# A change to a kernel

A Trainium2 kernel in raw Bass. Each change is traced through the code before it is run; then its result is given, and at the end why.

## The inputs

From the reference program:

~~~python
kernel_name = 'mk_xattn_ffn_d1_seqx_r4_7411a9'
~~~

The reference program's inputs, by name, type and shape:

~~~text
x: float32 [2, 512, 256]
ctx_1024: float32 [2, 1024, 256]
L0_xattn_cos: float32 [1024, 32]
L0_xattn_sin: float32 [1024, 32]
L0_xattn_ln_lat_g: float32 [256]
L0_xattn_ln_lat_b: float32 [256]
L0_xattn_ln_ctx_g: float32 [256]
L0_xattn_ln_ctx_b: float32 [256]
L0_xattn_Wq: float32 [256, 1024]
L0_xattn_Wkv: float32 [256, 2048]
L0_xattn_Wo: float32 [1024, 256]
L0_xattn_bo: float32 [256]
L0_ffn_wg: float32 [256, 8]
L0_ffn_W: float32 [8, 256, 256]
L0_ffn_b: float32 [8, 256]
~~~

## The kernel

This version passes the check below. Parts that the changes do not touch are left out, as marked.

~~~python
import concourse.bass as bass
from concourse import mybir
from concourse.alu_op_type import AluOpType as ALU
from contextlib import ExitStack
import math
FP32 = mybir.dt.float32
FP32R = mybir.dt.float32r
BF16 = mybir.dt.bfloat16
ACT = mybir.ActivationFunctionType
AX = mybir.AxisListType
PART = 128
BANK = 512
HEADS, DHEAD = 16, 64
EPS = 1e-5
CLIP = 11.0
SCALE = DHEAD ** -0.5
E_MIN, E_MAX = math.exp(-CLIP), math.exp(CLIP)
def xattn_moe_kernel(nc, x, ctx_1024, cos, sin, lat_g, lat_b, ctx_g, ctx_b, Wq, Wkv, Wo, bo, wg, W, b, out):
    BATCH, N, DIM = x.shape
    S = ctx_1024.shape[1]
    E = wg.shape[1]
    INNER = HEADS * DHEAD
    KT = DIM // PART
    NT = BATCH * N // PART
    NTB = N // PART
    ST = S // PART
    STA = BATCH * ST
    PAIRS = HEADS // 2
    PW = 2 * DHEAD
    PIECES = ST // 2
    CAP = BATCH * N // E
    assert BATCH == 2 and N == BANK and PW == PART and DIM == 256 and ST == 8
    x_v = x.rearrange("b (t p) d -> p (b t) d", p=PART)
    out_v = out.rearrange("b (t p) d -> p (b t) d", p=PART)
    ctx_v = ctx_1024.rearrange("b (t p) d -> p (b t) d", p=PART)
    cos_v = cos.rearrange("(t p) f -> p t f", p=PART)
    sin_v = sin.rearrange("(t p) f -> p t f", p=PART)
    Wq_v = Wq.rearrange("(k p) n -> p k n", p=PART)
    Wkv_v = Wkv.rearrange("(k p) (c n) -> p k c n", p=PART, c=2)
    Wo_v = Wo.rearrange("(r p) n -> p r n", p=PART)
    wg_v = wg.rearrange("(k p) e -> p k e", p=PART)
    W_v = W.rearrange("e (t p) h -> p (e t) h", p=PART)
    es = ExitStack()
    with es:
        def sb(name, shape, dt=FP32):
            return es.enter_context(nc.sbuf_tensor(name, shape, dt))
        def over(name, shape, place, dt=FP32):
            return nc.alloc_sbuf_tensor_at(name, shape, dt, offset=place)
        def sem(name):
            return es.enter_context(nc.semaphore(name))
        x_sb = sb("x_sb", [PART, NT, DIM])
        ctx_space = -(-nc.sbuf_base // 32) * 32
        ctxT_h = sb("ctxT_h", [PART, KT, STA * PART], FP32R)
        ctxT_l = sb("ctxT_l", [PART, KT, STA * PART], FP32R)
        x_space = -(-nc.sbuf_base // 32) * 32
        xT_h = sb("xT_h", [PART, KT, BATCH * N], FP32R)
        xT_l = sb("xT_l", [PART, KT, BATCH * N], FP32R)
        k_space = -(-nc.sbuf_base // 32) * 32
        k_stack = sb("k_stack", [PART, BATCH, 2, S], FP32R)
        q_high = sb("q_high", [PART, BATCH, 2, N], FP32R)
        q_low = sb("q_low", [PART, BATCH, 2, N], FP32R)
        v_space = -(-nc.sbuf_base // 32) * 32
        v_sb = sb("v_sb", [PART, BATCH, ST, PW])
        P_SLOTS = 4
        probs_space = -(-nc.sbuf_base // 32) * 32
        probs = sb("probs", [PART, P_SLOTS, 2, N])
        psum_acc = sb("psum_acc", [PART, BATCH, 2 * N])
        cosT = sb("cosT", [PART, ST, 2, 2, DHEAD // 2])
        sinT = sb("sinT", [PART, ST, 2, 2, DHEAD // 2])
        w_raw = sb("w_raw", [PART, KT, 3, PW])
        wkv_h = sb("wkv_h", [PART, KT, 2, PW], FP32R)
        wkv_l = sb("wkv_l", [PART, KT, 2, PW], FP32R)
        wq_h = sb("wq_h", [PART, KT, PW], FP32R)
        wq_l = sb("wq_l", [PART, KT, PW], FP32R)
        rope_a = sb("rope_a", [PART, 2, 2 * PW])
        rope_b = sb("rope_b", [PART, 2, 2 * PW])
        k_rot = sb("k_rot", [PART, 2, 2 * PW])
        kt_full = sb("kt_full", [PART, 2, BANK])
        o_raw = sb("o_raw", [PART, BATCH, N])
        den_sb = sb("den_sb", [64, BATCH, N])
        den_t = sb("den_t", [PART, BATCH, 8])
        rden_t = sb("rden_t", [PART, BATCH, 8])
        rden_b = sb("rden_b", [PART, BATCH, N])
        attn_T = sb("attn_T", [PART, PAIRS, BATCH * N])
        wo_sb = sb("wo_sb", [PART, PAIRS, DIM])
        ident = sb("ident", [PART, PART])
        ones = sb("ones", [PART, 32])
        lng = sb("lng", [PART, 4, KT])
        bo_b = sb("bo_b", [PART, DIM])
        wg_sb = sb("wg_sb", [PART, KT, E])
        b_sb = sb("b_sb", [E, DIM])
        GR = NTB + ST
        bn = sb("bn", [PART, GR, 6])
        mv = sb("mv", [PART, GR, 2])
        var = sb("var", [PART, GR])
        std = sb("std", [PART, GR])
        rs_a = sb("rs_a", [PART, GR])
        rs_b = sb("rs_b", [PART, GR])
        rstd = sb("rstd", [PART, GR])
        ones_b = sb("ones_b", [PART, PART], BF16)
        upper_b = sb("upper_b", [PART, PART], BF16)
        rank_w = sb("rank_w", [PART, E])
        logit = sb("logit", [PART, NT, E])
        lmax = sb("lmax", [PART, NT])
        shifted = sb("shifted", [PART, NT, E])
        expd = sb("expd", [PART, NT, E])
        esum = sb("esum", [PART, NT])
        gate = sb("gate", [PART, NT])
        first = sb("first", [PART, NT, E])
        fmax = sb("fmax", [PART, NT])
        mask = sb("mask", [PART, NT, E])
        mask_b = sb("mask_b", [PART, NT, E], BF16)
        weight = sb("weight", [PART, NT, E])
        ctx_n = attn_T[:, 0:4, :].rearrange("p a (t d) -> p (a t) d", d=DIM)
        x_n = probs[:, :, :, :].rearrange("p a h (t d) -> p (a h t) d", d=DIM)[:, 0:NT, :]
        full = psum_acc[:, :, :].rearrange("p b (c n) -> p (b c) n", n=BANK)
        w_bytes, tile_bytes = 4 * KT * E * DIM, 4 * NT * DIM
        WT_h = over("WT_h", [PART, KT, E, DIM], ctx_space, FP32R)
        WT_l = over("WT_l", [PART, KT, E, DIM], ctx_space + w_bytes, FP32R)
        W_nat = over("W_nat", [PART, E * KT, DIM], x_space)
        weight_T = over("weight_T", [E, NT * PART], x_space)
        x_1 = over("x_1", [PART, NT, DIM], k_space)
        x_1n = over("x_1n", [PART, NT, DIM], k_space + tile_bytes)
        x_1T = over("x_1T", [PART, KT, NT * PART], k_space + 2 * tile_bytes)
        acc = over("acc", [PART, NT, DIM], k_space + 3 * tile_bytes)
        x_1Th = over("x_1Th", [PART, KT, NT * PART], v_space, FP32R)
        x_1Tl = over("x_1Tl", [PART, KT, NT * PART], probs_space, FP32R)
        acc_odd = over("acc_odd", [PART, 2, DIM], probs_space + tile_bytes)
        psum = es.enter_context(nc.psum_tensor("psum", [PART, 8, BANK], FP32))
        scores = [psum[:, 0:2, :], psum[:, 2:4, :]]
        PROJ = (4, 5)
        o_ps = psum[:, 6, :]
        den_ps = psum[:, 7, :]
        scratch = nc.dram_tensor("rden_scratch", [BATCH, 2 * N], FP32, kind="Internal").ap()
        x_loaded = [sem(f"x_loaded_{half}") for half in range(BATCH)]
        ctx_loaded = [sem(f"ctx_loaded_{half}") for half in range(BATCH)]
        consts_loaded = sem("consts_loaded")
        cs_loaded, tail_loaded, consts_made = sem("cs_loaded"), sem("tail_loaded"), sem("consts_made")
        dve_step = sem("dve_step")
        pool_step = sem("pool_step")
        var_ready, std_ready = sem("var_ready"), sem("std_ready")
        ctx_normed, x_normed = sem("ctx_normed"), sem("x_normed")
        rstd_ready, turned_low_last = sem("rstd_ready"), sem("turned_low_last")
        turned, turned_full, turned_high, turned_low = sem("turned"), sem("turned_full"), sem("turned_high"), sem("turned_low")
        W_turned, W_high, W_low, W_loaded = sem("W_turned"), sem("W_high"), sem("W_low"), sem("W_loaded")
        w_loaded, w_high, w_split = sem("w_loaded"), sem("w_high"), sem("w_split")
        kv_done, kt_done, q_done, q_spread = sem("kv_done"), sem("kt_done"), sem("q_done"), sem("q_spread")
        v_copied, kt_copied, q_copied, q_split = sem("v_copied"), sem("kt_copied"), sem("q_copied"), sem("q_split")
        rope_terms, k_summed, k_high, k_low = sem("rope_terms"), sem("k_summed"), sem("k_high"), sem("k_low")
        s_done, exp_done, clipped, summed = sem("s_done"), sem("exp_done"), sem("clipped"), sem("summed")
        av_done, o_copied, den_done, den_copied = sem("av_done"), sem("o_copied"), sem("den_done"), sem("den_copied")
        den_turned, rden_made, rden_stored = sem("den_turned"), sem("rden_made"), sem("rden_stored")
        rden_spread, heads_normed = sem("rden_spread"), sem("heads_normed")
        bias_added = sem("bias_added")
        wo_part_done, wo_part_added = sem("wo_part_done"), sem("wo_part_added")
        wo_done, x1_made, x1n_made = sem("wo_done"), sem("x1_made"), sem("x1n_made")
        x1_turned, x1T_copied, x1T_high, x1T_low = sem("x1_turned"), sem("x1T_copied"), sem("x1T_high"), sem("x1T_low")
        logits_done = sem("logits_done")
        shifted_made, expd_made, mask_made = sem("shifted_made"), sem("expd_made"), sem("mask_made")
        ranks_done, weight_made, weight_turned = sem("ranks_done"), sem("weight_made"), sem("weight_turned")
        weightT_copied, bias_done, tile_made = sem("weightT_copied"), sem("bias_done"), sem("tile_made")
        ffn_done, ffn_added, out_stored = sem("ffn_done"), sem("ffn_added"), sem("out_stored")
        UNITS = 2 * PAIRS
        last_unit = UNITS - 1
        TURNS = KT * (ST // 4 + 1)
        CTX_TURNS = KT * (ST // 4)
        assert CTX_TURNS == PIECES
        TURN_BANKS = (0, 1, 2, 3, 6, 7)
        def above_zero(value):
            return not isinstance(value, int) or value > 0
        def turn_group(half, g):
            t4, k = divmod(g, KT)
            if t4 < ST // 4:
                t0 = half * ST + 4 * t4
                cols = slice(t0 * PART, (t0 + 4) * PART)
                return ctx_n, t0, k, ctxT_h[:, k, cols], ctxT_l[:, k, cols], 2
            t0 = half * NTB
            cols = slice(t0 * PART, (t0 + 4) * PART)
            return x_n, t0, k, xT_h[:, k, cols], xT_l[:, k, cols], 0
        def head_rows(h):
            return slice(h * DHEAD, (h + 1) * DHEAD)
        def kv_bank(p):
            return 0 if p == 0 else 1
        block = es.enter_context(nc.Block())
        @block.sync
        def _(sp):
            for half in range(BATCH):
                sp.dma_start(x_sb[:, half * NTB:(half + 1) * NTB, :], x_v[:, half * NTB:(half + 1) * NTB, :]).then_inc(x_loaded[half], 16)
                for h in range(2 * half, 2 * half + 2):
                    sp.dma_start(ctx_n[:, 4 * h:4 * h + 4, :], ctx_v[:, 4 * h:4 * h + 4, :]).then_inc(ctx_loaded[half], 16)
            def count(value):
                return value if isinstance(value, int) else sp.snap(sp.to_reg(value))
            sp.dma_start(w_raw[:, :, 0, :], Wq_v[:, :, 0:PW]).then_inc(w_loaded, 16)
            for c in range(2):
                sp.dma_start(w_raw[:, :, 1 + c, :], Wkv_v[:, :, c, 0:PW]).then_inc(w_loaded, 16)
            for h in range(2):
                sp.dma_start(cosT[:, :, h, 0, :], cos_v).then_inc(cs_loaded, 16)
                sp.dma_start(cosT[:, :, h, 1, :], cos_v).then_inc(cs_loaded, 16)
                sp.dma_start(sinT[:, :, h, 0, :], sin_v).then_inc(cs_loaded, 16)
                sp.dma_start(sinT[:, :, h, 1, :], sin_v).then_inc(cs_loaded, 16)
            sp.dma_start(wo_sb[:, :, :], Wo_v).then_inc(tail_loaded, 16)
            sp.dma_start(wg_sb[:, :, :], wg_v).then_inc(tail_loaded, 16)
            sp.dma_start(b_sb[:, :], b).then_inc(tail_loaded, 16)
            def sum_counts(u):
                return count(u - 1), count(u + 1), count(16 * (u + 1))
            def spread_sums(counts, b_):
                before, done, stored = counts
                sp.wait_ge(den_copied, done)
                for h in range(2):
                    sp.dma_start(den_t[64 * h:64 * h + 64, b_, :], den_sb[32 * h:32 * h + 1, b_, :]).then_inc(den_turned, 16)
                sp.wait_ge(rden_made, done)
                sp.dma_start(scratch[b_, :].rearrange("(p c) -> p c", c=8), rden_t[:, b_, :]).then_inc(rden_stored, 16)
                sp.wait_ge(rden_stored, stored)
                if above_zero(before):
                    sp.wait_ge(heads_normed, before)
                for h in range(2):
                    sp.dma_start(rden_b[64 * h:64 * h + 64, b_, :],
                                 scratch[b_:b_ + 1, h * N:(h + 1) * N].broadcast_to([64, N])).then_inc(rden_spread, 16)
            def spread_queries(done, bw):
                for parts, written in ((q_high, q_copied), (q_low, q_split)):
                    sp.wait_ge(written, done)
                    for h in range(2):
                        sp.dma_start(parts[(1 - h) * DHEAD:(2 - h) * DHEAD, bw, h, :].bitcast(FP32),
                                     parts[h * DHEAD:(h + 1) * DHEAD, bw, h, :].bitcast(FP32)).then_inc(q_spread, 16)
            def iteration(i, first=False):
                if not first:
                    sums_1 = sum_counts(2 * i - 1)
                queries_1 = count(4 * i + 4)
                sums_0 = sum_counts(2 * i)
                queries_0 = count(4 * i + 6)
                cols = bass.ds(count((i + 1) * PW), PW)
                sp.dma_start(w_raw[:, :, 0, :], Wq_v[:, :, cols]).then_inc(w_loaded, 16)
                for c in range(2):
                    sp.dma_start(w_raw[:, :, 1 + c, :], Wkv_v[:, :, c, cols]).then_inc(w_loaded, 16)
                spread_queries(queries_1, 1)
                if not first:
                    spread_sums(sums_1, 1)
                spread_queries(queries_0, 0)
                spread_sums(sums_0, 0)
            spread_queries(2, 0)
            iteration(0, first=True)
            with sp.Fori(1, PAIRS - 1) as i:
                iteration(i)
            spread_queries(2 * UNITS, 1)
            sp.dma_start(W_nat[:, :, :], W_v).then_inc(W_loaded, 16)
            spread_sums(sum_counts(last_unit - 2), 1)
            spread_sums(sum_counts(last_unit - 1), 0)
            spread_sums(sum_counts(last_unit), 1)
            for t in range(1, NT, 2):
                sp.wait_ge(tile_made, t + 1)
                sp.dma_start(out_v[:, t - 1:t + 1, :], acc[:, t - 1:t + 1, :]).then_inc(out_stored, 16)
            sp.wait_ge(out_stored, 16 * (NT // 2))
        @block.gpsimd
        def _(pool):
            steps = [0]
            def then(ins):
                steps[0] += 1
                ins.then_inc(pool_step, 1)
                pool.wait_ge(pool_step, steps[0])
            then(nc.gpsimd.memset(ident[:, :], 0.0))
            nc.gpsimd.affine_select(out=ident[:, :], in_=ident[:, :], compare_op=ALU.not_equal, fill=1.0, base=0,
                                    pattern=[[-1, PART]], channel_multiplier=1).then_inc(consts_made, 1)
            nc.gpsimd.memset(ones[:, :], 1.0).then_inc(consts_made, 1)
            with nc.allow_non_contiguous_dma(reason="256 values each"):
                for n, v in enumerate((lat_g, lat_b, ctx_g, ctx_b)):
                    pool.dma_start(lng[:, n, :], v.rearrange("(k p) -> p k", p=PART)).then_inc(consts_loaded, 16)
            pool.dma_start(bo_b[:, :], bo.rearrange("(o n) -> o n", o=1).broadcast_to([PART, DIM])).then_inc(consts_loaded, 16)
            one = ones[:, 0:1].unsqueeze(2).unsqueeze(3)
            def split_pair(i):
                pool.wait_ge(w_loaded, 48 * (i + 1))
                if above_zero(i):
                    pool.wait_ge(q_done, 2 * i)
                nc.gpsimd.tensor_tensor(wq_h[:, :, :], w_raw[:, :, 0, :], ones[:, 0:1].unsqueeze(2).broadcast_to([PART, KT, PW]),
                                        ALU.mult).then_inc(w_high, 1)
# ... lines 275 to 284 left out
            def low_keys(w, bw, half):
                pool.wait_ge(k_high, 4 * w + 2 * half + 2)
                cols = slice(half * BANK, (half + 1) * BANK)
                for h in range(2):
                    nc.gpsimd.tensor_tensor(k_stack[head_rows(1 - h), bw, h, cols], kt_full[head_rows(h), half, :],
                                            k_stack[head_rows(h), bw, h, cols].bitcast(FP32), ALU.subtract).then_inc(k_low, 1)
                    pool.wait_ge(k_low, 4 * w + 2 * half + h + 1)
            def iteration(i):
                split_pair(i + 1)
                pool.wait_ge(w_split, 2 * (i + 2))
                for half in range(2):
                    low_keys(2 * i + 1, 1, half)
                for half in range(2):
                    low_keys(2 * i + 2, 0, half)
            def low_turned(half, g):
                _, _, _, high, low, _ = turn_group(half, g)
                n = half * TURNS + g
                pool.wait_ge(turned_high, n + 1)
                nc.gpsimd.tensor_tensor(low, full[:, n % 4, :], high.bitcast(FP32), ALU.subtract).then_inc(turned_low, 1)
# ... lines 304 to 314 left out
            for half in range(2):
# ... lines 316 to 318 left out
                low_keys(0, 0, half)
            pool.wait_ge(x_normed, 2 * BATCH)
            pool.wait_ge(consts_loaded, 80)
            for t in range(NT):
                last = nc.gpsimd.tensor_tensor(x_sb[:, t, :], x_sb[:, t, :], bo_b[:, :], ALU.add)
            last.then_inc(bias_added, 1)
# ... lines 325 to 331 left out
        def _(act):
            def inverse_roots(n, sl):
                act.wait_ge(var_ready, n)
                nc.scalar.activation(std[:, sl], var[:, sl], ACT.Sqrt).then_inc(std_ready, 1)
            def scale_turned(half, g):
                _, _, k, high, _, c = turn_group(half, g)
                n = half * TURNS + g
                act.wait_ge(turned, n + 1)
                if n >= 4:
                    act.wait_ge(turned_low, n - 3)
                nc.scalar.activation(full[:, n % 4, :], psum[:, TURN_BANKS[g], :], ACT.Identity, scale=lng[:, c, k:k + 1],
                                     bias=lng[:, c + 1, k:k + 1]).then_inc(turned_full, 1)
                act.wait_ge(turned_full, n + 1)
                nc.scalar.copy(high, full[:, n % 4, :]).then_inc(turned_high, 1)
            def high_W(g):
                ep, k = divmod(g, KT)
                act.wait_ge(W_turned, g + 1)
                nc.scalar.copy(WT_h[:, k, 2 * ep:2 * ep + 2, :],
                               psum[:, g % 4, :].rearrange("p (e f) -> p e f", e=2)).then_inc(W_high, 1)
            def copy_v(w, bw, p):
                act.wait_ge(kv_done, PIECES * w + p + 1)
                nc.scalar.copy(v_sb[:, bw, 2 * p:2 * p + 2, :],
                               psum[:, PROJ[kv_bank(p)], 2 * PW:4 * PW].rearrange("p (t n) -> p t n", t=2)).then_inc(v_copied, 1)
            def copy_kt(w, bw, half):
                act.wait_ge(kt_done, PIECES * w + 2 * half + 2)
                if above_zero(w):
                    act.wait_ge(k_low, 4 * w + 2 * half - 2)
                nc.scalar.copy(kt_full[:, half, :], psum[:, PROJ[0], :]).then_inc(kt_copied, 1)
                act.wait_ge(kt_copied, 2 * w + half + 1)
                for h in range(2):
                    nc.scalar.copy(k_stack[head_rows(h), bw, h, half * BANK:(half + 1) * BANK],
                                   kt_full[head_rows(h), half, :]).then_inc(k_high, 1)
            def copy_q(w, bw):
                act.wait_ge(q_done, w + 1)
                for h in range(2):
                    rows = head_rows(h)
                    nc.scalar.copy(q_high[rows, bw, h, :], psum[rows, PROJ[1], :]).then_inc(q_copied, 1)
            def copy_o(u, b_):
                act.wait_ge(av_done, ST * (u + 1))
                if above_zero(u - 1):
                    act.wait_ge(heads_normed, u - 1)
                nc.scalar.copy(o_raw[:, b_, :], o_ps).then_inc(o_copied, 1)
            def copy_den(u, b_):
                act.wait_ge(den_done, u + 1)
                if above_zero(u - 1):
                    act.wait_ge(den_turned, 32 * (u - 1))
                nc.scalar.copy(den_sb[:, b_, :], den_ps[0:64, :]).then_inc(den_copied, 1)
            def unit(u, b_, before=True, after=True):
                w, bw = u + 1, 1 - b_
                for j in range(ST):
                    c = ST * u + j
                    act.wait_ge(s_done, c + 1)
                    if above_zero(c - P_SLOTS + 1):
                        act.wait_ge(av_done, c - P_SLOTS + 1)
                        jp = (j - P_SLOTS) % ST
                        act.wait_ge(summed, (ST - 1) * (u if j >= P_SLOTS else u - 1) + max(jp, 1))
                    nc.scalar.activation(probs[:, j % P_SLOTS, :, :], scores[j % 2], ACT.Exp, scale=SCALE).then_inc(exp_done, 1)
                    if before and j == 1:
                        copy_o(u - 1, bw)
# ... lines 391 to 417 left out
            for g in range(CTX_TURNS, TURNS):
                scale_turned(1, g)
            unit(0, 0, before=False)
            unit(1, 1)
            with act.Fori(1, PAIRS - 1) as i:
                unit(2 * i, 0)
                unit(2 * i + 1, 1)
            unit(last_unit - 1, 0)
            unit(last_unit, 1, after=False)
            copy_o(last_unit, 1)
            copy_den(last_unit, 1)
            def roots_x1(g):
                inverse_roots(5 + g, slice(g * NTB, (g + 1) * NTB))
            def copy_x1T(g):
                cols = slice(g * N, (g + 1) * N)
                for k in range(KT):
                    act.wait_ge(x1_turned, KT * g + k + 1)
                    nc.scalar.copy(x_1T[:, k, cols], psum[:, 4 + 2 * g + k, :]).then_inc(x1T_copied, 1)
                for k in range(KT):
                    act.wait_ge(x1T_copied, KT * g + k + 1)
                    nc.scalar.copy(x_1Th[:, k, cols], x_1T[:, k, cols]).then_inc(x1T_high, 1)
            def exp_logits(g):
                ts = slice(g * NTB, (g + 1) * NTB)
                act.wait_ge(shifted_made, g + 1)
                nc.scalar.activation(expd[:, ts, :], shifted[:, ts, :], ACT.Exp).then_inc(expd_made, 1)
            def copy_weightT(g):
                act.wait_ge(weight_turned, g + 1)
                nc.scalar.copy(weight_T[:, g * N:(g + 1) * N], psum[0:E, 4 + 2 * g, :]).then_inc(weightT_copied, 1)
# ... lines 446 to 458 left out
        def _(dve):
            steps = [0]
            def then(ins):
                steps[0] += 1
                ins.then_inc(dve_step, 1)
                dve.wait_ge(dve_step, steps[0])
            def inverse_std(sl, ready):
                dve.wait_ge(std_ready, ready)
                then(nc.vector.reciprocal(rs_a[:, sl], std[:, sl]))
                then(nc.vector.tensor_tensor(rs_b[:, sl], rs_a[:, sl], rs_a[:, sl], ALU.mult))
                then(nc.vector.tensor_tensor(rs_b[:, sl], rs_b[:, sl], var[:, sl], ALU.mult))
                then(nc.vector.tensor_scalar(rs_b[:, sl], rs_b[:, sl], -0.5, 1.5, ALU.mult, ALU.add))
                nc.vector.tensor_tensor(rstd[:, sl], rs_a[:, sl], rs_b[:, sl], ALU.mult).then_inc(rstd_ready, 1)
                dve.wait_ge(rstd_ready, ready)
            def stats(tiles, at):
                for t in range(tiles.shape[1]):
                    last = nc.vector.bn_stats(bn[:, at + t, :], tiles[:, t, :])
                then(last)
                for t in range(tiles.shape[1]):
                    last = nc.vector.bn_aggr(mv[:, at + t, :], bn[:, at + t, :])
                then(last)
            def add_eps(sl):
                nc.vector.tensor_scalar(var[:, sl], mv[:, sl, 1], EPS, None, ALU.add).then_inc(var_ready, 1)
            def normalise(dst, src, t, at):
                return nc.vector.tensor_scalar(dst[:, t, :], src[:, t, :], mv[:, at + t, 0:1], rstd[:, at + t:at + t + 1],
                                               ALU.subtract, ALU.mult)
            def x_stats(half):
                dve.wait_ge(x_loaded[half], 16)
                stats(x_sb[:, half * NTB:(half + 1) * NTB, :], 0)
            def ctx_stats(half):
                dve.wait_ge(ctx_loaded[half], 32)
                stats(ctx_n[:, half * ST:(half + 1) * ST, :], NTB)
                add_eps(slice(0, GR))
            def normalise_rows(half):
                x0, c0 = half * NTB, half * ST
                inverse_std(slice(0, GR), 2 * half + 1)
                for t in range(NTB):
                    last = normalise(x_n, x_sb, x0 + t, -x0)
                then(last)
                for t in range(ST):
                    normalise(ctx_n, ctx_n, c0 + t, NTB - c0).then_inc(ctx_normed, 1)
            def stats_again(half):
                x0 = half * NTB
                stats(x_n[:, x0:x0 + NTB, :], 0)
                add_eps(slice(0, NTB))
            def normalise_x_again(half):
                x0 = half * NTB
                inverse_std(slice(0, NTB), 2 * half + 2)
                for t in range(NTB):
                    last = normalise(x_n, x_n, x0 + t, -x0)
                last.then_inc(x_normed, 2)
            def low_turned(half, g):
                _, _, _, high, low, _ = turn_group(half, g)
                n = half * TURNS + g
                dve.wait_ge(turned_high, n + 1)
                nc.vector.tensor_tensor(low, full[:, n % 4, :], high.bitcast(FP32), ALU.subtract).then_inc(turned_low_last, 1)
            def rope(w, p):
                t = PIECES * w + p
                src = psum[:, PROJ[kv_bank(p)], 0:2 * PW].rearrange("p (a f c) -> p a f c", f=2, c=DHEAD // 2)
                cosv = cosT[:, 2 * p:2 * p + 2, :, :, :].rearrange("p t h f c -> p (t h) f c")
                sinv = sinT[:, 2 * p:2 * p + 2, :, :, :].rearrange("p t h f c -> p (t h) f c")
                a, bb, kr = rope_a[:, p % 2, :], rope_b[:, p % 2, :], k_rot[:, p % 2, :]
                a4 = a.rearrange("p (a f c) -> p a f c", f=2, c=DHEAD // 2)
                b4 = bb.rearrange("p (a f c) -> p a f c", f=2, c=DHEAD // 2)
                dve.wait_ge(v_copied, t + 1)
                nc.vector.tensor_tensor(a4, src, cosv, ALU.mult).then_inc(rope_terms, 1)
                nc.vector.tensor_tensor(b4, src[:, :, ::-1, :], sinv, ALU.mult).then_inc(rope_terms, 1)
                dve.wait_ge(rope_terms, 2 * (t + 1))
                if above_zero(t - 1):
                    dve.wait_ge(kt_done, t - 1)
                nc.vector.tensor_tensor(kr, a, bb, ALU.add).then_inc(k_summed, 1)
            def split_q(w, bw):
                dve.wait_ge(q_copied, 2 * (w + 1))
                for h in range(2):
                    rows = head_rows(h)
                    nc.vector.tensor_tensor(q_low[rows, bw, h, :], psum[rows, PROJ[1], :], q_high[rows, bw, h, :].bitcast(FP32),
                                            ALU.subtract).then_inc(q_split, 1)
            def invert_sums(u, b_):
                dve.wait_ge(den_turned, 32 * (u + 1))
                if above_zero(u - 1):
                    dve.wait_ge(rden_stored, 16 * (u - 1))
                nc.vector.reciprocal(rden_t[:, b_, :], den_t[:, b_, :]).then_inc(rden_made, 1)
            def norm_heads(i, u, b_):
                dve.wait_ge(rden_spread, 32 * (u + 1))
                dve.wait_ge(o_copied, u + 1)
                dst = attn_T[:, bass.ds(i, 1), b_ * N:(b_ + 1) * N].rearrange("p o n -> p (o n)")
                nc.vector.tensor_tensor(dst, o_raw[:, b_, :], rden_b[:, b_, :], ALU.mult).then_inc(heads_normed, 1)
            def add_part(t):
                dve.wait_ge(wo_part_done, t - t % 2 + 2)
                nc.vector.tensor_tensor(x_sb[:, t, :], psum[:, 4 + t // 2, (t % 2) * DIM:(t % 2 + 1) * DIM],
                                        x_sb[:, t, :], ALU.add).then_inc(wo_part_added, 1)
            def unit(i, u, b_, before=1, after=True):
                w, bw = u + 1, 1 - b_
                for j in range(ST):
                    c = ST * u + j
                    chunk = probs[:, j % P_SLOTS, :, :].rearrange("p h n -> p (h n)")
                    dve.wait_ge(exp_done, c + 1)
                    nc.vector.tensor_scalar(chunk, chunk, E_MIN, E_MAX, ALU.max, ALU.min).then_inc(clipped, 1)
                    if j >= 1:
                        dve.wait_ge(clipped, c + 1)
                        if j == 1 and before >= 2:
                            dve.wait_ge(den_done, u - 1)
                        if j >= 2:
                            dve.wait_ge(summed, (ST - 1) * u + j - 1)
                        prev = probs[:, 0, :, :].rearrange("p h n -> p (h n)") if j == 1 else psum_acc[:, b_, :]
                        nc.vector.tensor_tensor(psum_acc[:, b_, :], prev, chunk, ALU.add).then_inc(summed, 1)
                    if j == 1 and before >= 2:
                        norm_heads(i - 1, u - 2, b_)
                    if not after and 5 <= j < 7:
                        add_part(j - 5)
                    if after and j == 0:
                        split_q(w, bw)
                    if after and j < PIECES:
                        rope(w, j)
                    if j == 4 and before >= 1:
                        invert_sums(u - 1, bw)
            x_stats(0)
            ctx_stats(0)
            normalise_rows(0)
            stats_again(0)
            normalise_x_again(0)
            x_stats(1)
            ctx_stats(1)
            normalise_rows(1)
            dve.wait_ge(cs_loaded, 128)
            then(nc.vector.tensor_scalar(sinT[:, :, :, 0, :], sinT[:, :, :, 0, :], -1.0, None, ALU.mult))
# ... lines 585 to 598 left out
            unit(PAIRS - 1, last_unit - 1, 0, before=2)
            unit(PAIRS - 1, last_unit, 1, before=2, after=False)
            norm_heads(PAIRS - 1, last_unit - 1, 0)
            add_part(2)
            add_part(3)
            def slices(g):
                return slice(g * NTB, (g + 1) * NTB), range(g * NTB, (g + 1) * NTB)
            def x1_stats(g):
                ts, tiles = slices(g)
                for t in tiles:
                    dve.wait_ge(wo_done, t - t % 2 + 2)
                    nc.vector.tensor_tensor(x_1[:, t, :], psum[:, 4 + t // 2, (t % 2) * DIM:(t % 2 + 1) * DIM],
                                            x_sb[:, t, :], ALU.add).then_inc(x1_made, 1)
                dve.wait_ge(x1_made, (g + 1) * NTB)
                stats(x_1[:, ts, :], g * NTB)
                add_eps(ts)
            def x1_normalise(g):
                ts, tiles = slices(g)
                inverse_std(ts, 5 + g)
                for t in tiles:
                    normalise(x_1n, x_1, t, 0).then_inc(x1n_made, 1)
            def low_W(g):
                ep, k = divmod(g, KT)
                dve.wait_ge(W_high, g + 1)
                nc.vector.tensor_tensor(WT_l[:, k, 2 * ep:2 * ep + 2, :], psum[:, g % 4, :].rearrange("p (e f) -> p e f", e=2),
                                        WT_h[:, k, 2 * ep:2 * ep + 2, :].bitcast(FP32), ALU.subtract).then_inc(W_low, 1)
            def low_x1T(g):
                cols = slice(g * N, (g + 1) * N)
                for k in range(KT):
                    dve.wait_ge(x1T_high, KT * g + k + 1)
                    nc.vector.tensor_tensor(x_1Tl[:, k, cols], x_1T[:, k, cols], x_1Th[:, k, cols].bitcast(FP32),
                                            ALU.subtract).then_inc(x1T_low, 1)
            def choose(g):
# ... lines 632 to 649 left out
            def weigh_tokens(g):
                ts, _ = slices(g)
                dve.wait_ge(ranks_done, g + 1)
                then(nc.vector.scalar_tensor_tensor(out=weight[:, ts, :],
                                                    in0=psum[:, 5 + 2 * g, 0:NTB * E].rearrange("p (t e) -> p t e", e=E),
                                                    scalar=float(CAP), in1=mask[:, ts, :], op0=ALU.is_lt, op1=ALU.mult))
                nc.vector.tensor_tensor(weight[:, ts, :], weight[:, ts, :], gate[:, ts].unsqueeze(2).broadcast_to([PART, NTB, E]),
                                        ALU.mult).then_inc(weight_made, 1)
                dve.wait_ge(weight_made, g + 1)
            def add_experts(t):
                odd = acc_odd[:, t % 2, :]
                for e in range(E):
                    out_e = psum[:, e // 2, (e % 2) * DIM:(e % 2 + 1) * DIM]
                    w_e = weight[:, t, e:e + 1]
                    dve.wait_ge(ffn_done, (t * E + e) // 2 + 1)
# ... lines 665 to 674 left out
            def add_bias(t):
                dve.wait_ge(bias_done, t - t % 2 + 2)
                nc.vector.tensor_tensor(acc[:, t, :], psum[:, 4 + t // 2, (t % 2) * DIM:(t % 2 + 1) * DIM],
                                        acc[:, t, :], ALU.add).then_inc(tile_made, 1)
            dve.wait_ge(bias_added, 1)
# ... lines 680 to 703 left out
            for t in range(NTB):
                add_bias(t)
            for t in range(NTB, NT):
                add_experts(t)
                if t > NTB:
                    add_bias(t - 1)
            add_bias(NT - 1)
        @block.tensor
        def _(pe):
            def turn_rows(half, g):
                src, t0, k, _, _, _ = turn_group(half, g)
                if src is ctx_n:
                    pe.wait_ge(ctx_normed, t0 + 4)
                else:
                    pe.wait_ge(x_normed, 2 * (half + 1))
                if half:
                    pe.wait_ge(turned_full, g + 1)
                for n in range(4):
                    last = nc.tensor.transpose(psum[:, TURN_BANKS[g], n * PART:(n + 1) * PART],
                                               src[:, t0 + n, k * PART:(k + 1) * PART], ident[:, :])
                last.then_inc(turned, 1)
            def project_kv(w, bw, p):
                if p == 0:
                    if above_zero(w):
                        pe.wait_ge(kt_copied, 2 * w)
                elif p == 1:
                    pe.wait_ge(q_split, 2 * (w + 1))
                else:
                    pe.wait_ge(rope_terms, 2 * (PIECES * w + p))
                bank = psum[:, PROJ[kv_bank(p)], :].rearrange("p (c t n) -> p c t n", c=2, t=2)
                for t in range(2):
                    cols = slice((bw * ST + 2 * p + t) * PART, (bw * ST + 2 * p + t + 1) * PART)
                    terms = [(a, w_) for k in range(KT) for a, w_ in
                             ((ctxT_h[:, k, cols], wkv_h[:, k, :, :]), (ctxT_h[:, k, cols], wkv_l[:, k, :, :]),
                              (ctxT_l[:, k, cols], wkv_h[:, k, :, :]))]
                    for n, (a, w_) in enumerate(terms):
                        last = nc.tensor.matmul(bank[:, :, t, :], a, w_, start=(n == 0), stop=(n == len(terms) - 1))
                last.then_inc(kv_done, 1)
            def turn_keys(w, p):
                pe.wait_ge(k_summed, PIECES * w + p + 1)
                if p == 2:
                    pe.wait_ge(kt_copied, 2 * w + 1)
                for t in range(2):
                    cols = slice((2 * (p % 2) + t) * PART, (2 * (p % 2) + t + 1) * PART)
                    last = nc.tensor.transpose(psum[:, PROJ[0], cols], k_rot[:, p % 2, t * PW:(t + 1) * PW], ident[:, :])
                last.then_inc(kt_done, 1)
            def project_q(i, w, bw):
                pe.wait_ge(w_split, 2 * (i + 1))
                if above_zero(w):
                    pe.wait_ge(rope_terms, 2 * PIECES * w)
                cols = slice(bw * N, (bw + 1) * N)
                terms = [(w_, a) for k in range(KT) for w_, a in
                         ((wq_h[:, k, :], xT_h[:, k, cols]), (wq_h[:, k, :], xT_l[:, k, cols]),
                          (wq_l[:, k, :], xT_h[:, k, cols]))]
                for n, (w_, a) in enumerate(terms):
                    last = nc.tensor.matmul(psum[:, PROJ[1], :], w_, a, start=(n == 0), stop=(n == len(terms) - 1))
                last.then_inc(q_done, 1)
            def score(u, b_, j):
                c = ST * u + j
                if j == 0:
                    pe.wait_ge(k_low, 4 * u + 2)
                    pe.wait_ge(q_split, 2 * (u + 1))
                    pe.wait_ge(q_spread, 64 * (u + 1))
                if j == ST // 2:
                    pe.wait_ge(k_low, 4 * u + 4)
                if above_zero(c - 1):
                    pe.wait_ge(exp_done, c - 1)
                for h in range(2):
                    keys = k_stack[:, b_, h, j * PART:(j + 1) * PART]
                    nc.tensor.matmul(scores[j % 2][:, h, :], keys, q_high[:, b_, h, :], start=True, stop=False)
                    last = nc.tensor.matmul(scores[j % 2][:, h, :], keys, q_low[:, b_, h, :], start=False, stop=True)
                last.then_inc(s_done, 1)
            def weigh_values(u, b_, j):
                if j == 0:
                    pe.wait_ge(v_copied, PIECES * (u + 1))
                    if above_zero(u):
                        pe.wait_ge(o_copied, u)
                pe.wait_ge(clipped, ST * u + j + 1)
                for h in range(2):
                    last = nc.tensor.matmul(o_ps[64 * h:64 * h + 64, :], v_sb[:, b_, j, h * DHEAD:(h + 1) * DHEAD],
                                            probs[:, j % P_SLOTS, h, :], start=(j == 0), stop=(j == ST - 1))
                last.then_inc(av_done, 1)
            def sum_probs(u, b_):
                pe.wait_ge(summed, (ST - 1) * (u + 1))
                if above_zero(u):
                    pe.wait_ge(den_copied, u)
                for h in range(2):
                    last = nc.tensor.matmul(den_ps[32 * h:32 * h + 32, :], ones[:, :], psum_acc[:, b_, h * N:(h + 1) * N],
                                            start=True, stop=True)
                last.then_inc(den_done, 1)
            def turn_W(g):
                ep, k = divmod(g, KT)
                if g == 0:
                    pe.wait_ge(exp_done, ST * UNITS)
                    pe.wait_ge(W_loaded, 16)
                if g >= 4:
                    pe.wait_ge(W_low, g - 3)
                for n in range(4):
                    last = nc.tensor.transpose(psum[:, g % 4, n * PART:(n + 1) * PART],
                                               W_nat[:, 4 * ep + n, k * PART:(k + 1) * PART], ident[:, :])
                last.then_inc(W_turned, 1)
            def out_half(t):
                return psum[:, 4 + t // 2, (t % 2) * DIM:(t % 2 + 1) * DIM]
            def wo_part(t, pairs=range(PAIRS - 1)):
                for r in pairs:
                    last = nc.tensor.matmul(out_half(t), attn_T[:, r, t * PART:(t + 1) * PART], wo_sb[:, r, :],
                                            start=(r == 0), stop=(r == PAIRS - 2))
                if r == PAIRS - 2:
                    last.then_inc(wo_part_done, 1)
            def wo_last(g):
                pe.wait_ge(heads_normed, last_unit + g)
                pe.wait_ge(wo_part_added, (g + 1) * NTB)
                for t in range(g * NTB, (g + 1) * NTB):
                    nc.tensor.matmul(out_half(t), attn_T[:, PAIRS - 1, t * PART:(t + 1) * PART], wo_sb[:, PAIRS - 1, :],
                                     start=True, stop=True).then_inc(wo_done, 1)
            def unit(i, u, b_, before=True, after=True):
                w, bw, iw = u + 1, 1 - b_, i + b_
                if not after:
                    pe.wait_ge(tail_loaded, 48)
                    pe.wait_ge(heads_normed, last_unit - 2)
                    pe.wait_ge(kt_copied, 2 * UNITS)
# ... lines 825 to 866 left out
            pe.wait_ge(turned_low_last, TURNS - CTX_TURNS)
            unit(0, 0, 0, before=False)
            unit(0, 1, 1)
            with pe.Fori(1, PAIRS - 1) as i:
                unit(i, 2 * i, 0)
                unit(i, 2 * i + 1, 1)
            unit(PAIRS - 1, last_unit - 1, 0)
            unit(PAIRS - 1, last_unit, 1, after=False)
            weigh_values(last_unit, 1, ST - 1)
            sum_probs(last_unit, 1)
            def turn_x1(g):
                for k in range(KT):
                    for n in range(NTB):
                        t = g * NTB + n
                        pe.wait_ge(x1n_made, t + 1)
                        last = nc.tensor.transpose(psum[:, 4 + 2 * g + k, n * PART:(n + 1) * PART],
                                                   x_1n[:, t, k * PART:(k + 1) * PART], ident[:, :])
                    last.then_inc(x1_turned, 1)
            def gate_logits(g):
                pe.wait_ge(x1T_copied, KT * (g + 1))
                for n in range(NTB):
                    t = g * NTB + n
                    for k in range(KT):
                        last = nc.tensor.matmul(psum[:, 4 + 2 * g, n * E:(n + 1) * E], x_1T[:, k, t * PART:(t + 1) * PART],
                                                wg_sb[:, k, :], start=(k == 0), stop=(k == KT - 1))
                last.then_inc(logits_done, 1)
            def experts(t):
# ... lines 894 to 896 left out
                for ep in range(E // 2):
# ... lines 898 to 902 left out
                    terms = [(a, w_) for k in range(KT) for a, w_ in
                             ((x_1Th[:, k, cols], WT_h[:, k, pair, :]), (x_1Th[:, k, cols], WT_l[:, k, pair, :]),
                              (x_1Tl[:, k, cols], WT_h[:, k, pair, :]))]
                    for n, (a, w_) in enumerate(terms):
                        last = nc.tensor.matmul(psum[:, ep, :], a, w_.rearrange("p e f -> p (e f)"),
                                                start=(n == 0), stop=(n == len(terms) - 1))
                    last.then_inc(ffn_done, 1)
            def ranks(g):
                pe.wait_ge(consts_made, 5)
                pe.wait_ge(mask_made, g + 1)
                for n in range(NTB):
                    t = g * NTB + n
                    for t2 in range(t + 1):
                        last = nc.tensor.matmul(psum[:, 5 + 2 * g, n * E:(n + 1) * E], (upper_b if t2 == t else ones_b)[:, :],
                                                mask_b[:, t2, :], start=(t2 == 0), stop=(t2 == t))
                last.then_inc(ranks_done, 1)
            def turn_weights(g):
                pe.wait_ge(weight_made, g + 1)
                for n in range(NTB):
                    last = nc.tensor.transpose(psum[0:E, 4 + 2 * g, n * PART:(n + 1) * PART], weight[:, g * NTB + n, :],
                                               ident[:, :])
                last.then_inc(weight_turned, 1)
            def experts_bias(g):
                pe.wait_ge(weightT_copied, g + 1)
                for t in range(g * NTB, (g + 1) * NTB):
                    nc.tensor.matmul(out_half(t), weight_T[:, t * PART:(t + 1) * PART], b_sb[:, :],
                                     start=True, stop=True).then_inc(bias_done, 1)
            wo_last(0)
            for g in range(E // 2):
# ... lines 932 to 955 left out
            experts_bias(1)
            for t in range(5, NT):
                experts(t)
_INS = ['x', 'ctx_1024', 'L0_xattn_cos', 'L0_xattn_sin', 'L0_xattn_ln_lat_g', 'L0_xattn_ln_lat_b', 'L0_xattn_ln_ctx_g',
        'L0_xattn_ln_ctx_b', 'L0_xattn_Wq', 'L0_xattn_Wkv', 'L0_xattn_Wo', 'L0_xattn_bo', 'L0_ffn_wg', 'L0_ffn_W', 'L0_ffn_b']
_OUTS = [((2, 512, 256), 'float32')]
def kernel(**inputs):
# ... lines 963 to 965 left out
    from concourse.bass_utils import run_bass_kernel_spmd as _run
    nc = _bacc.Bacc("TRN2", target_bir_lowering=False, num_devices=1)
    arrays, args = {}, []
    for name in _INS:
        a = _np.ascontiguousarray(inputs[name])
        arrays[f"in_{name}_dram"] = a
        args.append(nc.dram_tensor(f"in_{name}_dram", a.shape, _mybir.dt.from_np(a.dtype), kind="ExternalInput").ap())
    for i, (shape, dtype) in enumerate(_OUTS):
        dt = _mybir.dt.from_np(_np.dtype(dtype))
        args.append(nc.dram_tensor(f"out_{i}_dram", shape, dt, kind="ExternalOutput").ap())
# ... lines 976 to 979 left out
~~~

## The check

Each version is built for the chip and then run in the instruction-level simulator with its race detector on. The run must end, and the outputs must be finite and agree with the reference within bounds. A version can fail by a data race, a semaphore race, a deadlock, NaN or inf, wrong values, a read of memory that it has not written, or a refusal by the build. The simulator fills memory that was never written with NaN and refuses most reads of bytes that still belong to an earlier tile.

## Change 1, to the kernel above

~~~diff
--- before.py
+++ after.py
@@ -58,7 +58,7 @@
         k_space = -(-nc.sbuf_base // 32) * 32
         k_stack = sb("k_stack", [PART, BATCH, 2, S], FP32R)
         q_high = sb("q_high", [PART, BATCH, 2, N], FP32R)
-        q_low = sb("q_low", [PART, BATCH, 2, N], FP32R)
+        q_low = sb("q_low", [PART, BATCH, N], FP32R)
         v_space = -(-nc.sbuf_base // 32) * 32
         v_sb = sb("v_sb", [PART, BATCH, ST, PW])
         P_SLOTS = 4
@@ -217,11 +217,10 @@
                     sp.dma_start(rden_b[64 * h:64 * h + 64, b_, :],
                                  scratch[b_:b_ + 1, h * N:(h + 1) * N].broadcast_to([64, N])).then_inc(rden_spread, 16)
             def spread_queries(done, bw):
-                for parts, written in ((q_high, q_copied), (q_low, q_split)):
-                    sp.wait_ge(written, done)
-                    for h in range(2):
-                        sp.dma_start(parts[(1 - h) * DHEAD:(2 - h) * DHEAD, bw, h, :].bitcast(FP32),
-                                     parts[h * DHEAD:(h + 1) * DHEAD, bw, h, :].bitcast(FP32)).then_inc(q_spread, 16)
+                sp.wait_ge(q_copied, done)
+                for h in range(2):
+                    sp.dma_start(q_high[head_rows(1 - h), bw, h, :].bitcast(FP32),
+                                 q_high[head_rows(h), bw, h, :].bitcast(FP32)).then_inc(q_spread, 16)
             def iteration(i, first=False):
                 if not first:
                     sums_1 = sum_counts(2 * i - 1)
@@ -531,7 +530,7 @@
                 dve.wait_ge(q_copied, 2 * (w + 1))
                 for h in range(2):
                     rows = head_rows(h)
-                    nc.vector.tensor_tensor(q_low[rows, bw, h, :], psum[rows, PROJ[1], :], q_high[rows, bw, h, :].bitcast(FP32),
+                    nc.vector.tensor_tensor(q_low[rows, bw, :], psum[rows, PROJ[1], :], q_high[rows, bw, h, :].bitcast(FP32),
                                             ALU.subtract).then_inc(q_split, 1)
             def invert_sums(u, b_):
                 dve.wait_ge(den_turned, 32 * (u + 1))
@@ -763,15 +762,17 @@
                 if j == 0:
                     pe.wait_ge(k_low, 4 * u + 2)
                     pe.wait_ge(q_split, 2 * (u + 1))
-                    pe.wait_ge(q_spread, 64 * (u + 1))
+                    pe.wait_ge(q_spread, 32 * (u + 1))
                 if j == ST // 2:
                     pe.wait_ge(k_low, 4 * u + 4)
                 if above_zero(c - 1):
                     pe.wait_ge(exp_done, c - 1)
-                for h in range(2):
-                    keys = k_stack[:, b_, h, j * PART:(j + 1) * PART]
-                    nc.tensor.matmul(scores[j % 2][:, h, :], keys, q_high[:, b_, h, :], start=True, stop=False)
-                    last = nc.tensor.matmul(scores[j % 2][:, h, :], keys, q_low[:, b_, h, :], start=False, stop=True)
+                keys = k_stack[:, b_, :, j * PART:(j + 1) * PART]
+                for h in range(2):
+                    nc.tensor.matmul(scores[j % 2][:, h, :], keys[:, h, :], q_high[:, b_, h, :], start=True, stop=False)
+                for h in range(2):
+                    last = nc.tensor.matmul(scores[j % 2][:, h, :], keys[head_rows(h), h, :], q_low[head_rows(h), b_, :],
+                                            start=False, stop=True)
                 last.then_inc(s_done, 1)
             def weigh_values(u, b_, j):
                 if j == 0:
~~~

### Trace

1. The hunks.
- Hunk 1: `q_low` goes from `[PART, BATCH, 2, N]` to `[PART, BATCH, N]`. Every later `sb` tensor, `v_space` and `probs_space` move down.
- Hunk 2: `spread_queries` drops the two `q_low` DMAs and SP's `q_split` wait. It touches `q_spread`.
- Hunk 3: `split_q` writes `q_low[rows, bw, :]`.
- Hunk 4: `score` waits for `q_spread >= 32 * (u + 1)`. It issues both high matmuls first, then two low matmuls on partitions `head_rows(h)` only, into `scores[j % 2]` (banks 0,1 or 2,3).

2. Hunk 1, the overlays at `k_space`. `tile_bytes` = 4·8·256 = 8192.
- `x_1`, `x_1n`, `x_1T` and `acc` take `k_space` + 0 to 32768.
- Sizes per partition: `k_stack` 2·2·1024·4 = 16384, `q_high` 2·2·512·4 = 8192, `q_low` 8192 before and 2·512·4 = 4096 now.
- Before, `v_space` = `k_space` + 32768, exactly the end of `acc`.
- Now `v_space` = `k_space` + 28672, while `acc` still runs from 24576 to 32768.
- Each `acc` tile is 1024 bytes, so tiles 0 to 3 lie over `q_low`, and tiles 4 to 7 lie over `v_space` + 0 to 4096.

3. What else sits at `v_space`? `x_1Th = over("x_1Th", [PART, KT, NT * PART], v_space, FP32R)`.
- Each k-slab is 1024·4 = 4096 bytes, so `x_1Th[:, 0, :]` is `v_space` + 0 to 4096. These are the bytes of `acc[:, 4:8, :]`.
- Token tile t of the slab is 128·4 = 512 bytes.
- `acc` tile 4 covers token tiles 0 and 1, tile 5 covers 2 and 3, tile 6 covers 4 and 5, and tile 7 covers 6 and 7.
- `v_sb` (2·8·128·4 = 8192 bytes) still matches `x_1Th`, and `probs_space` follows it, so `x_1Tl` and `acc_odd` keep their places relative to `probs`.

4. Accesses to `x_1Th[:, 0, :]`.
- ACT writes it in `copy_x1T`: `nc.scalar.copy(x_1Th[:, k, cols], ...).then_inc(x1T_high, 1)`.
- DVE reads it in `low_x1T`.
- PE reads `x_1Th[:, k, cols]` in `experts(t)`. Each `ep` group ends in `ffn_done`, and `add_experts` waits `ffn_done >= (t * E + e) // 2 + 1`, which gives E/2 groups per t.
- Writers of `acc`: `add_bias(t)` (printed) and whatever `add_experts(t)` does. `add_bias` reads `acc[:, t, :]` as an input, so something writes the tile earlier.
- The writing lines of `add_experts`, the `cols` and waits of `experts`, and the order of DVE's middle calls are left out.

5. Does a write of `acc` tile t (4 to 7) meet a read of the aliased token tiles that is not ordered before it? Take `experts(t)` as reading token tile t.
- t = 4: the aliased tiles are 0 and 1. DVE has passed `ffn_done >= 4E/2 + 1`. Matmuls complete in program order (the Trainium skill, "TensorE: Matmul & The Clock Gate"), so the reads by `experts(0)` and `experts(1)` are over.
- t = 5: tiles 2 and 3, closed by the same wait at 5E/2 + 1.
- t = 6: tiles 4 and 5. The first wait, 6E/2 + 1, lies past all 6E/2 groups of `experts(0..5)`. Closed.
- t = 7: tiles 6 and 7. Tile 6 is closed by the wait at 7E/2 + 1. Tile 7 is the operand of `experts(7)` itself.

6. `acc` tile 7 against `experts(7)`.
- For e = 0 DVE waits `ffn_done >= 7E/2 + 1`, which covers only group `ep = 0`.
- Groups `ep = 1` to `E/2 - 1` each read `x_1Th[:, 0, cols]` again in their `terms`.
- The wait stands inside `for e in range(E)`, so expert results are consumed one at a time. `acc_odd` holds only an `odd` partial.
- A write of `acc[:, 7, :]` for an early e therefore lands in bytes 512 to 1023 of the tile, which is token tile 7, while PE's later groups can still read them.
- No printed PE wait holds those groups back, and no printed DVE wait puts the early write after them.
- Even a hidden wait that frees bank `ep` would refer to `add_experts(6)`, because bank `ep` is reused per t.
- `add_bias(7)` is safe, since it follows the last wait, 8E/2.
- The exact write line is not printed. The overlap and the per-expert wait are printed, and they point to an unordered DVE write against a PE read. If later groups read after the write, tile 7's results are also corrupt.

7. Hunk 2, the count. Each unit now issues 2 DMAs, 2·16 = 32.
- u = 0 waits for 32, u = 7 for 256, u = 15 for 512.
- The calls are `spread_queries(2, 0)`, two per `iteration` for i = 0 to 6, and the final one: 16 calls, total 512. The numbers agree.
- Can unit u+1's DMAs fill unit u's count? Unit u+1's spread waits for `q_copied >= 2(u+2)`. That follows `q_done` of `project_q` for w = u+1, whose place in PE's `unit` is left out.
- The removed `sp.wait_ge(q_split, done)` guarded only the `q_low` DMAs.
- The `q_high` DMA reads `head_rows(h)` of slot h, which `split_q` also only reads, and writes `head_rows(1 - h)`, which `split_q` does not touch.

8. Hunk 3.
- h = 0 writes `q_low[0:64, bw, :]` and h = 1 writes `q_low[64:128, bw, :]`, so all 128 partitions are written before `score` passes `q_split >= 2 * (u + 1)`.
- The output is [64, 512], like both inputs, with one PSUM input.
- Overwrite against the readers of unit u−2: `split_q` follows `q_copied`, which follows `q_done`, a later PE matmul.

9. Hunk 4, values and operands.
- `k_stack[head_rows(h), bw, h]` holds the high keys (`copy_kt`) and `head_rows(1 - h)` holds the low keys (`low_keys`).
- The first matmul gives kh·qh + kl·qh. The new second gives kh·ql, with both operands starting at partition 0 or 64 and K = 64.
- Only kl·ql is dropped, a product of two small residuals. The projections already omit that term in their three-term lists, so the error stays second order.
- Flags: each head has its own bank, so `start=True` for h = 1 clears bank 1 (or 3) and leaves bank 0 (or 2) alone.

10. Hunk 4, neighbours on PE.
- The two low matmuls use row tiles 0 and 64, and they write different banks, which meets the rule against two row tiles sharing a bank (the Trainium skill, "PSUM — Partial Sum Buffer").
- The low matmul for head 0 shares bank 0 with its 128-row high matmul, with one matmul between them. Head 1 is the same.
- The measured collision concerns row tiles of one tiling mode. For a full-array write followed by a 64-row write, the Trainium skill does not say. That leaves a possible bank conflict, also a race.
- Whether the build accepts a float32r matmul with K = 64 at partition 64 is not stated either.

11. Weighing.
- A build refusal of the K = 64 operands would come first, but no stated rule forbids them.
- A PSUM conflict in `score` is possible early and would fall in the same class as the main finding.
- The overlap of `acc` tile 7 with `x_1Th[:, 0, 896:1024]` is fixed by the byte sums of steps 2 and 3 and does not depend on the schedule.
- The forecast is a data race in the expert phase, between DVE's write of `acc[:, 7, :]` and PE's reads in `experts(7)`.
- Wrong values are the fallback if hidden waits happen to order the write before the later reads.

Verdict before the run: it fails with a data race (chance of passing: 7 in 100).

### Result

The version read memory that it had not written, or went out of bounds.

~~~text
RuntimeError: Attempt to read data for sbuf tensor x_1Th_57 (id: 70) accessed memory that's potentially conflicting with
  - acc_56 (line 48, 
~~~

## Trying a fix

Steps 2, 3 and 6 found this overlap. The cut message names its pair: a read of `x_1Th_57` (id 70) against `acc_56`. The smaller `q_low` moved `v_space` 4096 bytes into `acc`. The repair reserves those 4096 bytes before `v_space`, which restores every later offset too.

~~~diff
--- before.py
+++ after.py
@@ -60,4 +60,5 @@
         q_high = sb("q_high", [PART, BATCH, 2, N], FP32R)
         q_low = sb("q_low", [PART, BATCH, N], FP32R)
+        acc_room = sb("acc_room", [PART, BATCH, N])
         v_space = -(-nc.sbuf_base // 32) * 32
         v_sb = sb("v_sb", [PART, BATCH, ST, PW])
~~~

`k_stack`, `q_high`, `q_low` and `acc_room` take 16384 + 8192 + 4096 + 4096 = 32768 bytes, so `acc` ends exactly at `v_space`, and the space total is that of the passing kernel. The two DMAs per unit and the K = 64 matmuls stay. Their counts agree at 512. The remaining risk is a fault in the score matmuls or in query ordering that the stopped run had not yet reported. Chance of passing: 88 in 100.

The patched version passed the check.

The run confirms that reserving the 4096 bytes cures the fault: `acc` no longer shares bytes with `x_1Th`, and no order is added. The patch gives up the space that the smaller `q_low` freed, but keeps two DMAs per unit and the K = 64 matmuls. `acc_room` is tied to `acc` by size alone, so another shape change could reopen the overlap. No hunk was tested alone, and the patched version was not run on a chip.

## Why change 1 failed

The check's own rule decides the case: the simulator refuses most reads of bytes that still belong to another tensor's tile. The code gives `acc` a place counted from `k_space`, and `x_1Th` starts at `v_space`, which is taken from `nc.sbuf_base` after `q_low` is allocated. Before the change, the exact fit of `acc` below `v_space` kept them apart.

The likely pair is DVE's write of `acc[:, 7, :]` and a later group of `experts(7)`. The write line is left out, and so are the `cols` and the waits of `experts`, so this pair is inferred; the message and the byte sums fix only the two tensors.

A chip would likely be harmed too (not run). The Trainium skill, "Trainium Architecture — The Big Picture", says engines synchronize only through semaphores, and no printed wait keeps PE's later reads ahead of that write, so `acc` values could enter the matmul as `x_1Th`.

The trace in hindsight. Steps 2, 3, 5 and 6 hold, and their numbers recount correctly. Step 11 went wrong: "The forecast is a data race in the expert phase". It assumed the checker would judge the two accesses by their order, and never applied the stated rule that the simulator "refuses most reads of bytes that still belong to an earlier tile". The printed `over("acc", ...)` and `over("x_1Th", ...)` lines give the bytes two names, and step 6 already had an `x_1Th` read able to follow an `acc` write. That points to a possible refused read beside the data race. Step 11's fallback of wrong values misses the same rule: with the write ordered before the later reads, the read would still be refused.

Step 7 left the `q_spread` count open, and step 10 raised a bank conflict and a refusal of the K = 64 operands. The patched version keeps those lines and passes, so the build accepts them and the simulator does not object; the chip is not run.

To carry over. When a tensor's shape changes in a kernel that places overlays at offsets taken from `nc.sbuf_base`, recompute every overlay's byte range. Where two differently named live tensors then share bytes and a read under one name can follow a write under the other, with no new write under the first name between them, expect the simulator's refusal of that read (it refuses most such reads), or a data race where nothing orders the two.
